# A change to a kernel

A Trainium2 kernel in raw Bass. Each change is traced through the code before it is run; then its result is given, and at the end why.

## The inputs

The reference program's inputs, by name, type and shape:

~~~text
x: float32 [2, 256, 128]
ctx_1024: float32 [2, 512, 128]
L0_attn_sink_bias: float32 []
L0_attn_Wq: float32 [128, 128]
L0_attn_bq: float32 [128]
L0_attn_Wk: float32 [32, 128]
L0_attn_bk: float32 [32]
L0_attn_Wv: float32 [32, 128]
L0_attn_bv: float32 [32]
L0_attn_Wo: float32 [128, 128]
L0_attn_bo: float32 [128]
L0_xattn_Wq: float32 [128, 128]
L0_xattn_Wk: float32 [128, 128]
L0_xattn_Wv: float32 [128, 128]
L0_xattn_Wo: float32 [128, 128]
L0_ffn_router_weight: float32 [8, 128]
L0_ffn_router_bias: float32 [8]
L0_ffn_gate_up_proj: float32 [8, 128, 512]
L0_ffn_gate_up_bias: float32 [8, 512]
L0_ffn_down_proj: float32 [8, 256, 128]
L0_ffn_down_bias: float32 [8, 128]
~~~

## The kernel

This version passes the check below.

~~~python
import numpy as np
import concourse.bass as bass
from concourse import mybir
from contextlib import ExitStack
P = 128
B, S, D = 2, 256, 128
T = B * S
NT = T // P
SK = 512
NKT = SK // P
H1, KV, HD1, WIN = 8, 2, 16, 32
H2, HD2 = 16, 8
NE, FI = 8, 256
NC = FI // P
TERMS = 6
SLOTS = 8
NPARTS = 3
NPAIR = H2 // 2
QUADS = 4
UNITS = B * QUADS
STEPS = 4 * UNITS
LAG2 = 8
LAGV = 2
RING = 4
LAST = STEPS + LAG2 + LAGV + 1
NX = B * NE
AHEAD = 4
FFN_FROM = STEPS
EPS = 1e-5
ONES2 = float(np.uint32(0x3F803F80).view(np.float32))
MASKED = -1e30
STRIP = (P, P + WIN)
HB = (4, 3)
VC = 2 * HD1
Q_PARTS = (0, 0, 0, 1, 1, 2)
K_PARTS = (0, 1, 2, 0, 1, 0)
PACK1 = dict(ident=P, wq=P, wk=P, wv=P, bq=1, bk=1, sink=1, head=H1, wo=P, bv=P, bo=D)
PACK2 = dict(wq=P, wk=P, wv=P, wo=P, wr=NE, br=NE, gub=4 * NE, iota=NE)
def columns(pack):
    at, out = 0, {}
    for name, n in pack.items():
        out[name] = (at, at + n)
        at += n
    return out, at
def build(nc, x, ctxT, pack1, pack2, maskc, gu, dn, db, out):
    fp32, bf16, u32 = mybir.dt.float32, mybir.dt.bfloat16, mybir.dt.uint32
    ALU, ACT, AX = mybir.AluOpType, mybir.ActivationFunctionType, mybir.AxisListType
    c1, n1 = columns(PACK1)
    c2, n2 = columns(PACK2)
    with ExitStack() as ctx:
        def sb(name, shape, dt=fp32):
            return ctx.enter_context(nc.sbuf_tensor(name, shape, dt))
        def sem(name):
            return ctx.enter_context(nc.semaphore(name))
        xs = sb("xs", [P, NT, D])
        xbo = sb("xbo", [P, NT, D])
        w1 = sb("w1", [P, n1])
        w2 = sb("w2", [P, n2])
        msk = sb("msk", [P, 4 * P + 3 * STRIP[1] + P], bf16)
        ctx_sb = sb("ctx_sb", [P, B * SK])
        db_sb = sb("db_sb", [NE, D])
        stats = sb("stats", [P, 3, NT, 6])
        mv = sb("mv", [P, 3, NT, 2])
        veps = sb("veps", [P, 3, NT])
        mhalf = sb("mhalf", [P, NT])
        rstd = sb("rstd", [P, 3, NT])
        xn = sb("xn", [P, 3, NT, D])
        xnT = sb("xnT", [P, 3, T])
        qT = sb("qT", [P, T])
        kT = sb("kT", [P, T])
        vpad = sb("vpad", [P, NT, H1, VC])
        vspill = sb("vspill", [WIN, B, H1, VC])
        negm1 = sb("negm1", [P, NT, H1])
        rmax1 = sb("rmax1", [P, NT, H1])
        sums1 = sb("sums1", [P, NT, H1])
        esink = sb("esink", [P, NT, H1])
        den1 = sb("den1", [P, NT, H1])
        rden1 = sb("rden1", [P, NT, H1])
        pT1 = sb("pT1", [P, 2, H1, P])
        pTs = sb("pTs", [WIN, H1, WIN])
        oT1 = sb("oT1", [P, 2, P])
        x1 = sb("x1", [P, NT, D])
        kparts = sb("kparts", [P, SLOTS, B * SK], bf16)
        qparts = sb("qparts", [P, SLOTS, T], bf16)
        kst = sb("kst", [P, NPAIR, B * SK], bf16)
        qst = sb("qst", [P, NPAIR, B, 2, S], bf16)
        vaug = sb("vaug", [P, B * NKT, H2, 32])
        m2 = sb("m2", [P, NT, H2])
        nmr = sb("nmr", [P, 2, 2, 2, 2])
        nmq = sb("nmq", [P, 2, 2, 2, HD2, 2], bf16)
        nmp = sb("nmp", [4 * HD2, 2, S], bf16)
        pT2 = sb("pT2", [P, RING, 4, S])
        kres = pT2[:, :, :, :].rearrange("p a b c -> p (a b c)")[:, 2 * H1 * STRIP[1]:2 * H1 * STRIP[1] + B * SK]
        pn1 = pT2[:, :, :, :].rearrange("p a b c -> p (a b c)")[:, 0:2 * H1 * STRIP[1]].rearrange("p (n h j) -> p n h j", n=2, h=H1)
        big = sb("big", [P, 14 * T])
        oq = sb("oq", [P, 2, S])
        rs2 = sb("rs2", [P, NT, H2])
        o2 = xs
        o2T = sb("o2T", [P, T])
        x2 = sb("x2", [P, NT, D])
        lg = sb("lg", [P, NT, NE])
        lmax = sb("lmax", [P, NT])
        ex = sb("ex", [P, NT, NE])
        esum = sb("esum", [P, NT])
        rsum = sb("rsum", [P, NT])
        sc = sb("sc", [P, NT, NE])
        top = sb("top", [P, NT, 8])
        topi = sb("topi", [P, NT, 8], u32)
        topf = sb("topf", [P, NT, 8])
        hit = sb("hit", [P, 2, NT, NE])
        hw = sb("hw", [P, 2, NT, NE])
        cw = sb("cw", [P, NT, NE])
        cwT = sb("cwT", [NE, T])
        cwh = sb("cwh", [P, NT, NE])
        bup = sb("bup", [P, 4 * NE])
        spare = big
        g1, th, u1, u3, gu3 = (spare[:, 2 * S * k:2 * S * (k + 1)].rearrange("p (n t) -> p n t", n=2) for k in range(5))
        act_sb = spare[:, 10 * S:10 * S + AHEAD * NC * S].rearrange("p (n c t) -> p n c t", n=AHEAD, c=NC)
        qres = spare[:, H1 * T + 2 * H1 * STRIP[1]:H1 * T + 2 * H1 * STRIP[1] + T]
        kexp = spare[:, 0:H1 * T].rearrange("p (h t) -> p h t", h=H1)
        p1 = spare[:, H1 * T:H1 * T + 2 * H1 * STRIP[1]].rearrange("p (n h j) -> p n h j", n=2, h=H1)
        wexp = sb("wexp", [P, NE * 2 * FI + NE * NC * D])
        gu_sb = wexp[:, 0:NE * 2 * FI].rearrange("p (e n) -> p e n", e=NE)
        dn_sb = wexp[:, NE * 2 * FI:].rearrange("p (e c d) -> p e c d", e=NE, c=NC)
        acc = xbo
        wcol = lambda name: w1[:, c1[name][0]:c1[name][1]]
        xcol = lambda name: w2[:, c2[name][0]:c2[name][1]]
        identf = wcol("ident")
        mask_at = (msk[:, 0:4 * P], msk[:, 4 * P:4 * P + 3 * STRIP[1]])
        identb = msk[:, 4 * P + 3 * STRIP[1]:]
        ps = ctx.enter_context(nc.psum_tensor("ps", [P, 8, 512], fp32))
        psb = lambda b: ps[:, b, :]
        d_x, d_w1, d_msk, d_ctx, d_w2, d_gu, d_dn = (sem(n) for n in
                                                     ("d_x", "d_w1", "d_msk", "d_ctx", "d_w2", "d_gu", "d_dn"))
        d_kst = [sem(f"d_kst{u}") for u in range(QUADS)]
        d_qst = [sem(f"d_qst{k}") for k in range(B * NPAIR)]
        d_nm = [sem(f"d_nm{u}") for u in range(UNITS)]
        d_out = sem("d_out")
        zeroed = sem("zeroed")
        ones_ready = sem("ones_ready")
        vzeroed = sem("vzeroed")
        chain = sem("chain")
        kmid_ready = sem("kmid_ready")
        var_ready, rstd_ready, xn_ready, xbo_ready = sem("var_ready"), sem("rstd_ready"), sem("xn_ready"), sem("xbo_ready")
        xnT_ps, xnT_ready = sem("xnT_ps"), sem("xnT_ready")
        kv2_ps = sem("kv2_ps")
        khi_ready, kres_ready, kparts_ready, vaug_ready = (sem("khi_ready"), sem("kres_ready"), sem("kparts_ready"), sem("vaug_ready"))
        qkv1_ps = sem("qkv1_ps")
        qT_ready, kT_ready, kexp_ready, vpad_ready = sem("qT_ready"), sem("kT_ready"), sem("kexp_ready"), sem("vpad_ready")
        s1_ps, negm1_ready, p1_ready, esink_ready, pn1_ready = (sem("s1_ps"), sem("negm1_ready"), sem("p1_ready"), sem("esink_ready"), sem("pn1_ready"))
        spill_ready = sem("spill_ready")
        pT1_ps, pT1a_ready, pT1b_ready = sem("pT1_ps"), sem("pT1a_ready"), sem("pT1b_ready")
        q2_ps, qhi_ready, qres_ready, qparts_ready = sem("q2_ps"), sem("qhi_ready"), sem("qres_ready"), sem("qparts_ready")
        s2_ps, m2_ready = sem("s2_ps"), sem("m2_ready")
        gu3_ready, th_ready, u3_ready, bup_ready = sem("gu3_ready"), sem("th_ready"), sem("u3_ready"), sem("bup_ready")
        nmq_ready = sem("nmq_ready")
        m7_full, m7_read = sem("m7_full"), sem("m7_read")
        st_ps, p2_ready = sem("st_ps"), sem("p2_ready")
        pv_step, oq_ready, oqT_ps, o2_ready = sem("pv_step"), sem("oq_ready"), sem("oqT_ps"), sem("o2_ready")
        lg_ps, lg_ready, ex_ready, cw_ready = sem("lg_ps"), sem("lg_ready"), sem("ex_ready"), sem("cw_ready")
        cwT_ps, cwT_ready, db_ps, acc_ready = sem("cwT_ps"), sem("cwT_ready"), sem("db_ps"), sem("acc_ready")
        g_ps, u_ps, g1_ready, sg_ready, u1_ready = sem("g_ps"), sem("u_ps"), sem("g1_ready"), sem("sg_ready"), sem("u1_ready")
        u2_ready, glu_ready, act_ready, dn_ps, dn_used = (sem("u2_ready"), sem("glu_ready"), sem("act_ready"), sem("dn_ps"), sem("dn_used"))
        block = ctx.enter_context(nc.Block())
        turned_at = lambda g: (g - LAG2 - LAGV - 4) // 4 if g >= LAG2 + LAGV + 4 and (g - LAG2 - LAGV) % 4 == 0 else None
        def uses_at(g):
            out = [("o1", 3), ("y1", 3)] if g == 3 else []
            if g % 4 == 0 and 4 <= g < STEPS + 4:
                out.append(("maxima", g // 4 - 1))
            if turned_at(g) is not None:
                out.append(("outputs", turned_at(g)))
            return out + [u for at, u in ((5, ("xn2", 1)), (6, ("q2", 1)), (27, ("o2T", 0)), (29, ("y2", 0)), (31, ("xn3", 0)),
                                          (33, ("router", 0)), (35, ("cwT", 0)), (37, ("bias", 0))) if at == g]
        chunk_at = {**{FFN_FROM + n: n for n in range(NC * AHEAD)}, **{41: 8, 43: 9}}
        CHUNKS_IN_STEPS = len(chunk_at)
        LATE = {10: ("o2T", 1), 11: ("y2", 1), 14: ("xn3", 1), 15: ("router", 1), 20: ("cwT", 1), 21: ("bias", 1)}
        Y2_CHUNK, ROUTER_CHUNK = (n for n in sorted(LATE) if LATE[n][0] in ("y2", "router"))
        USES = [("q1", 0), ("o1", 0), ("y1", 0), ("o1", 1), ("y1", 1), ("xn2", 0), ("q2", 0), ("o1", 2), ("y1", 2)] + [u for g in range(LAST + 1) for u in uses_at(g)] + [LATE[n] for n in sorted(LATE)]
        use = {u: k for k, u in enumerate(USES)}
        heads_of_bank = lambda k: [(i, min(i + HB[k], H1)) for i in range(0, H1, HB[k])]
        s1_bank = lambda t: (0, 2, 0, 4)[t]
        M7 = 7
        unit = lambda u: (u // QUADS, u % QUADS)
        @block.sync
        def _(sp):
            sp.dma_start(xs[:, :, :], x.rearrange("(t p) d -> p t d", p=P)).then_inc(d_x, 16)
            sp.dma_start(w1[:, :], pack1).then_inc(d_w1, 16)
            sp.dma_start(msk[:, :], maskc).then_inc(d_msk, 16)
            sp.dma_start(gu_sb[:, :, :], gu.rearrange("e p n -> p e n")).then_inc(d_gu, 16)
            sp.dma_start(dn_sb[:, :, :, :], dn.rearrange("e (c p) d -> p e c d", p=P)).then_inc(d_dn, 16)
            sp.dma_start(db_sb[:, :], db).then_inc(d_dn, 16)
            sp.wait_ge(khi_ready, 2)
            sp.wait_ge(kmid_ready, 1)
            sp.wait_ge(kparts_ready, 4)
            sp.wait_ge(ones_ready, 1)
            for pair in range(NPAIR):
                sp.dma_start(kst[:, pair, :], kparts[2 * pair * HD2:2 * (pair + 1) * HD2, :, :]).then_inc(d_kst[pair // 2], 16)
            def stack_queries(b, pairs):
                sp.wait_ge(qparts_ready, 2 * (b + 1))
                sp.wait_ge(m7_read, use["q2", b] + 1)
                sp.wait_ge(ones_ready, 2)
                sp.wait_ge(zeroed, 4)
                for pair in pairs:
                    for s in range(2):
                        h = 2 * pair + s
                        sp.dma_start(qst[64 * s:64 * (s + 1), pair, b, s, :],
                                     qparts[h * HD2:(h + 1) * HD2, :, b * S:(b + 1) * S]).then_inc(d_qst[b * NPAIR + pair], 16)
            def stack_maxima(u):
                b, quad = unit(u)
                sp.wait_ge(m7_read, use["maxima", u] + 1)
                for s in range(2):
                    sp.dma_start(qst[64 * s + TERMS:64 * (s + 1):SLOTS, 2 * quad:2 * quad + 2, b, s, :],
                                 nmp[2 * HD2 * s:2 * HD2 * (s + 1), u % 2, :]).then_inc(d_nm[u], 16)
            stack_queries(0, range(NPAIR))
            stack_maxima(0)
            stack_maxima(1)
            stack_queries(1, range(0, 4))
            stack_maxima(2)
            stack_queries(1, range(4, NPAIR))
            for u in range(3, UNITS):
                stack_maxima(u)
            for b in range(B):
                sp.wait_ge(acc_ready, 2 * (b + 1))
                sp.dma_start(out[b * S:(b + 1) * S, :].rearrange("(t p) d -> p t d", p=P), acc[:, 2 * b:2 * b + 2, :]).then_inc(d_out, 16)
            sp.wait_ge(d_out, 16 * B)
        def gate_times_up(pool, n):
            pool.wait_ge(g1_ready, n + 1)
            pool.wait_ge(u3_ready, n + 1)
            if n >= 2:
                pool.wait_ge(act_ready, n - 1)
            nc.gpsimd.tensor_tensor(gu3[:, n % 2, :], g1[:, n % 2, :], u3[:, n % 2, :], ALU.mult).then_inc(gu3_ready, 1)
        @block.gpsimd
        def _(pool):
            nc.gpsimd.memset(mhalf[:, :], -0.5).then_inc(zeroed, 1)
            nc.gpsimd.memset(vaug[:, :, :, :], 0.0).then_inc(zeroed, 1)
            pool.wait_ge(var_ready, 1)
            pool.wait_ge(zeroed, 2)
            nc.gpsimd.tensor_tensor(rstd[:, 0, :], veps[:, 0, :], mhalf[:, :], ALU.pow).then_inc(rstd_ready, 1)
            nc.gpsimd.memset(vaug[:, :, :, HD2:HD2 + 1], 1.0).then_inc(zeroed, 1)
            nc.gpsimd.memset(kparts[:, TERMS:SLOTS, :].rearrange("p a b -> p (a b)").bitcast(fp32), ONES2).then_inc(ones_ready, 1)
            nc.gpsimd.memset(qparts[:, TERMS:SLOTS, :].rearrange("p a b -> p (a b)").bitcast(fp32), 0.0).then_inc(ones_ready, 1)
            nc.gpsimd.memset(nmq[:, :, :, :, :, :].rearrange("p a b c d e -> p (a b c d e)").bitcast(fp32), 0.0).then_inc(ones_ready, 1)
            nc.gpsimd.memset(qst[:, :, :, :, :].rearrange("p a b c d -> p (a b c d)").bitcast(fp32), 0.0).then_inc(zeroed, 1)
            pool.wait_ge(d_x, 16)
            pool.wait_ge(d_w1, 16)
            nc.gpsimd.tensor_tensor(xbo[:, :, :], xs[:, :, :], wcol("bo").unsqueeze(1).to_broadcast([P, NT, D]), ALU.add).then_inc(xbo_ready, 1)
            pool.wait_ge(kres_ready, 1)
            nc.gpsimd.tensor_copy(kparts[:, 1, :], kres[:, :]).then_inc(kmid_ready, 1)
            nc.gpsimd.tensor_copy(kparts[:, 4, :], kres[:, :]).then_inc(kparts_ready, 1)
            pool.wait_ge(kmid_ready, 1)
            nc.gpsimd.tensor_tensor(kparts[:, 2, :], kres[:, :], kparts[:, 1, :], ALU.subtract).then_inc(kparts_ready, 1)
            pool.wait_ge(d_w2, 16)
            nc.gpsimd.tensor_scalar(bup[:, :], xcol("gub"), 1.0, None, ALU.add).then_inc(bup_ready, 1)
            for k, (n, b) in enumerate(((1, 0), (1, 1), (2, 0), (2, 1))):
                if k == 3:
                    for chunk in range(Y2_CHUNK):
                        gate_times_up(pool, chunk)
                pool.wait_ge(var_ready, 2 + k)
                nc.gpsimd.tensor_tensor(rstd[:, n, 2 * b:2 * b + 2], veps[:, n, 2 * b:2 * b + 2], mhalf[:, 0:2], ALU.pow).then_inc(rstd_ready, 1)
            for n in range(Y2_CHUNK, NX * NC):
                gate_times_up(pool, n)
        @block.scalar
        def _(act):
            act.dma_start(ctx_sb[:, :], ctxT).then_inc(d_ctx, 16)
            act.dma_start(w2[:, :], pack2).then_inc(d_w2, 16)
            act.wait_ge(xnT_ps, 1)
            nc.scalar.activation(xnT[:, 0, :], psb(6), ACT.Copy).then_inc(xnT_ready, 1)
            act.wait_ge(qkv1_ps, 1)
            nc.scalar.activation(kT[:, :], psb(0), ACT.Identity, bias=wcol("bk")).then_inc(kT_ready, 1)
            def context_keys():
                act.wait_ge(kv2_ps, 1)
                for c in range(2):
                    nc.scalar.activation(kparts[:, 0, c * 512:(c + 1) * 512], psb(5 + c), ACT.Copy).then_inc(khi_ready, 1)
            def context_values():
                act.wait_ge(khi_ready, 2)
                for j, term in enumerate((3, 5)):
                    nc.scalar.activation(kparts[:, term, :], kparts[:, 0, :], ACT.Copy).then_inc(kparts_ready, 1)
                act.wait_ge(kv2_ps, 2)
                act.wait_ge(zeroed, 3)
                for c in range(2):
                    nc.scalar.activation(vaug[:, 4 * c:4 * c + 4, :, 0:HD2],
                                         psb(5 + c).rearrange("p (t h d) -> p t h d", t=4, d=HD2), ACT.Copy).then_inc(vaug_ready, 1)
            def softmax1(t):
                k = t % 2
                act.wait_ge(negm1_ready, t + 1)
                for i, (h0, h1) in enumerate(heads_of_bank(k)):
                    for h in range(h0, h1):
                        src = ps[:, s1_bank(t) + i, (h - h0) * STRIP[k]:(h - h0 + 1) * STRIP[k]]
                        if t >= 2 and h == 0:
                            act.wait_ge(pn1_ready, t - 1)
                        nc.scalar.activation(p1[:, k, h, 0:STRIP[k]], src, ACT.Exp, bias=negm1[:, t, h:h + 1],
                                             accum_out=sums1[:, t, h:h + 1]).then_inc(p1_ready, 1)
                nc.scalar.activation(esink[:, t, :], negm1[:, t, :], ACT.Exp, bias=wcol("sink")).then_inc(esink_ready, 1)
            def pT1_half(t):
                act.wait_ge(pT1_ps, t + 1)
                if t >= 2:
                    act.wait_ge(m7_full, use["o1", t - 2] + 1)
                nc.scalar.activation(pT1[:, t % 2, 0:4, :], psb(s1_bank(t)).rearrange("p (h q) -> p h q", h=4), ACT.Copy).then_inc(pT1a_ready, 1)
            def turn1(t):
                act.wait_ge(m7_full, use["o1", t] + 1)
                nc.scalar.activation(oT1[:, t % 2, :], ps[:, M7, 0:P], ACT.Copy).then_inc(m7_read, 1)
            def single(kind, b):
                k = use[kind, b]
                cols = slice(b * S, (b + 1) * S)
                if kind in ("xn2", "o2T", "xn3"):
                    dst = {"xn2": xnT[:, 1, cols], "o2T": o2T[:, cols], "xn3": xnT[:, 2, cols]}[kind]
                    act.wait_ge(m7_full, k + 1)
                    nc.scalar.activation(dst, ps[:, M7, 0:S], ACT.Copy).then_inc(m7_read, 1)
                if kind == "q2":
                    act.wait_ge(m7_full, k + 1)
                    nc.scalar.activation(qparts[:, 0:3, cols], ps[:, M7, 0:S].unsqueeze(1).to_broadcast([P, 3, S]), ACT.Copy).then_inc(qhi_ready, 1)
                if kind == "router":
                    act.wait_ge(lg_ready, b + 1)
                    nc.scalar.activation(ex[:, 2 * b:2 * b + 2, :], lg[:, 2 * b:2 * b + 2, :], ACT.Exp).then_inc(ex_ready, 1)
            softmax1(0)
            context_keys()
            softmax1(1)
            pT1_half(0)
            turn1(0)
            context_values()
            pT1_half(1)
            turn1(1)
            single("xn2", 0)
            single("q2", 0)
            softmax1(2)
            pT1_half(2)
            turn1(2)
            softmax1(3)
            def exponentials(g):
                if g >= RING:
                    act.wait_ge(pv_step, g - RING + 1)
                for pair in range(2):
                    n = 2 * g + pair
                    act.wait_ge(st_ps, n + 1)
                    nc.scalar.activation(pT2[:, g % RING, 2 * pair:2 * pair + 2, :],
                                         psb(4 + n % 2).rearrange("p (s q) -> p s q", s=2), ACT.Exp,
                                         scale=float(HD2) ** -0.5).then_inc(p2_ready, 1)
            def out_quad(u):
                act.wait_ge(pv_step, 4 * u + 4)
                if u >= 2:
                    act.wait_ge(m7_full, use["outputs", u - 2] + 1)
                nc.scalar.activation(oq[:, u % 2, :], ps[:, 6, 0:S], ACT.Copy).then_inc(oq_ready, 1)
            def expert_half(n):
                bias_u = bup[:, 4 * (n // NC % NE) + NC + n % NC:4 * (n // NC % NE) + NC + n % NC + 1]
                act.wait_ge(u_ps, n + 1)
                if n == 0:
                    act.wait_ge(bup_ready, 1)
                if n >= 2:
                    act.wait_ge(u3_ready, n - 1)
                nc.scalar.activation(u1[:, n % 2, :], ps[:, 2 + n % 2, 0:S], ACT.Identity, bias=bias_u).then_inc(u1_ready, 1)
                act.wait_ge(g1_ready, n + 1)
                if n >= 2:
                    act.wait_ge(act_ready, n - 1)
                nc.scalar.activation(th[:, n % 2, :], g1[:, n % 2, :], ACT.Tanh, scale=0.5 * 1.702).then_inc(th_ready, 1)
            for g in range(LAST + 1):
                if LAG2 <= g < STEPS + LAG2:
                    exponentials(g - LAG2)
                if g == 2:
                    pT1_half(3)
                if g == 3:
                    turn1(3)
                if g >= LAG2 + LAGV and (g - LAG2 - LAGV) % 4 == 3:
                    out_quad((g - LAG2 - LAGV) // 4)
                for kind, k in uses_at(g):
                    if kind not in ("maxima", "outputs", "o1", "y1"):
                        single(kind, k)
                if g in chunk_at:
                    expert_half(chunk_at[g])
            for n in range(CHUNKS_IN_STEPS, NX * NC):
                if n in LATE:
                    single(*LATE[n])
                expert_half(n)
        @block.vector
        def _(dve):
            links = [0]
            def link(ins):
                links[0] += 1
                ins.then_inc(chain, 1)
                dve.wait_ge(chain, links[0])
            def moments(n, src, tiles):
                for t in tiles:
                    links[0] += 1
                    nc.vector.bn_stats(stats[:, n, t, :], src[:, t, :]).then_inc(chain, 1)
                dve.wait_ge(chain, links[0])
                for t in tiles:
                    last = nc.vector.bn_aggr(mv[:, n, t, :], stats[:, n, t, :])
                link(last)
                tt = slice(tiles[0], tiles[-1] + 1)
                nc.vector.tensor_scalar(veps[:, n, tt], mv[:, n, tt, 1], EPS, None, ALU.add).then_inc(var_ready, 1)
            def normalise(n, src, tiles, k):
                dve.wait_ge(rstd_ready, k)
                for t in tiles:
                    nc.vector.tensor_scalar(xn[:, n, t, :], src[:, t, :], mv[:, n, t, 0:1], rstd[:, n, t:t + 1],
                                            ALU.subtract, ALU.mult).then_inc(xn_ready, 1)
            tiles_of = lambda b: range(2 * b, 2 * b + 2)
            nc.vector.memset(vpad[:, :, :, :], 0.0).then_inc(vzeroed, 1)
            nc.vector.memset(vspill[:, :, :, :], 0.0).then_inc(vzeroed, 1)
            dve.wait_ge(d_x, 16)
            moments(0, xs, range(NT))
            normalise(0, xs, range(NT), 1)
            dve.wait_ge(d_w1, 16)
            dve.wait_ge(m7_full, use["q1", 0] + 1)
            nc.vector.tensor_scalar(qT[:, :], psb(M7), wcol("bq"), float(HD1) ** -0.5, ALU.add, ALU.mult).then_inc(m7_read, 1)
            dve.wait_ge(kT_ready, 1)
            def spread_keys(b):
                cols = slice(b * S, (b + 1) * S)
                for h in range(H1):
                    nc.vector.tensor_scalar(kexp[:, h, cols], kT[:, cols], w1[:, c1["head"][0] + h:c1["head"][0] + h + 1], None, ALU.mult).then_inc(kexp_ready, 1)
            by_pair = lambda v: v.rearrange("p h c -> p (h c)").rearrange("p (g k d) -> p g k d", k=4, d=HD1)[:, :, 0:4:3, :]
            rows = lambda v: v.rearrange("p (g r d) -> p g r d", r=2, d=HD1)
            spread_keys(0)
            dve.wait_ge(qkv1_ps, 2)
            dve.wait_ge(vzeroed, 2)
            for b in range(B):
                nc.vector.tensor_tensor(by_pair(vspill[:, b, :, :]), rows(ps[0:WIN, 2, b * P:(b + 1) * P]), rows(wcol("bv")[0:WIN]), ALU.add).then_inc(vpad_ready, 1)
            for t in range(NT):
                nc.vector.tensor_tensor(by_pair(vpad[:, t, :, :]), rows(ps[:, 5, t * P:(t + 1) * P]), rows(wcol("bv")), ALU.add).then_inc(vpad_ready, 1)
            def context_keys():
                dve.wait_ge(khi_ready, 2)
                link(nc.vector.tensor_tensor(kres[:, 0:512], psb(5), kparts[:, 0, 0:512], ALU.subtract))
                nc.vector.tensor_tensor(kres[:, 512:1024], psb(6), kparts[:, 0, 512:1024], ALU.subtract).then_inc(kres_ready, 1)
            def maxima1(t):
                k = t % 2
                dve.wait_ge(s1_ps, t + 1)
                if k == 0:
                    link(nc.vector.tensor_reduce(rmax1[:, t, :], ps[:, s1_bank(t):s1_bank(t) + 2, :].rearrange("p b (h j) -> p (b h) j", h=4), AX.X, ALU.max))
                else:
                    a = s1_bank(t)
                    nc.vector.tensor_reduce(rmax1[:, t, 0:6].rearrange("p (b h) -> p b h", b=2),
                                            ps[:, a:a + 2, 0:3 * STRIP[1]].rearrange("p b (h j) -> p b h j", h=3), AX.X, ALU.max)
                    link(nc.vector.tensor_reduce(rmax1[:, t, 6:8], ps[:, a + 2, 0:2 * STRIP[1]].rearrange("p (h j) -> p h j", h=2), AX.X, ALU.max))
                nc.vector.tensor_scalar(negm1[:, t, :], rmax1[:, t, :], wcol("sink"), -1.0, ALU.max, ALU.mult).then_inc(negm1_ready, 1)
            def normalise_p(t):
                k = t % 2
                dve.wait_ge(p1_ready, H1 * (t + 1))
                dve.wait_ge(esink_ready, t + 1)
                link(nc.vector.tensor_tensor(den1[:, t, :], sums1[:, t, :], esink[:, t, :], ALU.add))
                link(nc.vector.reciprocal(rden1[:, t, :], den1[:, t, :]))
                if t >= 2:
                    dve.wait_ge(pT1_ps, t - 1)
                nc.vector.tensor_tensor(pn1[:, k, :, 0:STRIP[k]], p1[:, k, :, 0:STRIP[k]],
                                        rden1[:, t, :].unsqueeze(2).to_broadcast([P, H1, STRIP[k]]), ALU.mult).then_inc(pn1_ready, 1)
                if k == 1:
                    dve.wait_ge(pn1_ready, t + 1)
                    if t == 3:
                        dve.wait_ge(m7_full, use["o1", 1] + 1)
                    nc.vector.transpose(pTs[:, :, :], pn1[0:WIN, 1, :, 0:WIN]).then_inc(spill_ready, 1)
            def pT1_half(t):
                dve.wait_ge(pT1_ps, t + 1)
                if t >= 2:
                    dve.wait_ge(m7_full, use["o1", t - 2] + 1)
                nc.vector.tensor_copy(pT1[:, t % 2, 4:8, :], psb(s1_bank(t) + 1).rearrange("p (h q) -> p h q", h=4)).then_inc(pT1b_ready, 1)
            def residual1(t):
                dve.wait_ge(m7_full, use["y1", t] + 1)
                dve.wait_ge(xbo_ready, 1)
                nc.vector.tensor_tensor(x1[:, t, :], ps[:, M7, P:2 * P], xbo[:, t, :], ALU.add).then_inc(m7_read, 1)
            def single(kind, b):
                k = use[kind, b]
                cols = slice(b * S, (b + 1) * S)
                tt = slice(2 * b, 2 * b + 2)
                if kind == "q2":
                    dve.wait_ge(qhi_ready, b + 1)
                    link(nc.vector.tensor_tensor(qres[:, cols], ps[:, M7, 0:S], qparts[:, 0, cols], ALU.subtract))
                    nc.vector.tensor_copy(qparts[:, 3, cols], qres[:, cols]).then_inc(qparts_ready, 1)
                    nc.vector.tensor_copy(qparts[:, 4, cols], qres[:, cols]).then_inc(qparts_ready, 1)
                    dve.wait_ge(qparts_ready, 2 * b + 1)
                    nc.vector.tensor_tensor(qparts[:, 5, cols], qres[:, cols], qparts[:, 3, cols], ALU.subtract).then_inc(m7_read, 1)
                if kind == "y2":
                    dve.wait_ge(m7_full, k + 1)
                    nc.vector.tensor_tensor(x2[:, tt, :], ps[:, M7, 0:S].rearrange("p (t d) -> p t d", t=2), x1[:, tt, :], ALU.add).then_inc(m7_read, 1)
                    dve.wait_ge(m7_read, k + 1)
                    moments(2, x2, tiles_of(b))
                if kind == "router":
                    dve.wait_ge(m7_full, k + 1)
                    br = xcol("br").unsqueeze(1).to_broadcast([P, 2, NE])
                    nc.vector.tensor_tensor(lg[:, tt, :], ps[:, M7, 0:2 * NE].rearrange("p (t e) -> p t e", e=NE), br, ALU.add).then_inc(m7_read, 1)
                    dve.wait_ge(m7_read, k + 1)
                    link(nc.vector.tensor_reduce(lmax[:, tt], lg[:, tt, :], AX.X, ALU.max))
                    nc.vector.tensor_tensor(lg[:, tt, :], lg[:, tt, :], lmax[:, tt].unsqueeze(2).to_broadcast([P, 2, NE]), ALU.subtract).then_inc(lg_ready, 1)
                if kind == "cwT":
                    dve.wait_ge(m7_full, k + 1)
                    nc.vector.tensor_copy(cwT[:, cols], ps[0:NE, M7, 0:S]).then_inc(m7_read, 1)
                if kind == "bias":
                    dve.wait_ge(m7_full, k + 1)
                    nc.vector.tensor_tensor(acc[:, tt, :], ps[:, M7, 0:S].rearrange("p (t d) -> p t d", t=2), x2[:, tt, :], ALU.add).then_inc(m7_read, 1)
            def top_two(b):
                tt = slice(2 * b, 2 * b + 2)
                dve.wait_ge(ex_ready, b + 1)
                link(nc.vector.tensor_reduce(esum[:, tt], ex[:, tt, :], AX.X, ALU.add))
                link(nc.vector.reciprocal(rsum[:, tt], esum[:, tt]))
                link(nc.vector.tensor_tensor(sc[:, tt, :], ex[:, tt, :], rsum[:, tt].unsqueeze(2).to_broadcast([P, 2, NE]), ALU.mult))
                for t in tiles_of(b):
                    last = nc.vector.max(top[:, t, :], sc[:, t, :])
                link(last)
                for t in tiles_of(b):
                    last = nc.vector.max_index(topi[:, t, :], top[:, t, :], sc[:, t, :])
                link(last)
                link(nc.vector.tensor_copy(topf[:, tt, :], topi[:, tt, :]))
                iota = xcol("iota").unsqueeze(1).to_broadcast([P, 2, NE])
                for k in range(2):
                    last = nc.vector.tensor_tensor(hit[:, k, tt, :], iota, topf[:, tt, k:k + 1].to_broadcast([P, 2, NE]), ALU.is_equal)
                link(last)
                for k in range(2):
                    last = nc.vector.tensor_tensor(hw[:, k, tt, :], hit[:, k, tt, :], top[:, tt, k:k + 1].to_broadcast([P, 2, NE]), ALU.mult)
                link(last)
                nc.vector.tensor_tensor(cw[:, tt, :], hw[:, 0, tt, :], hw[:, 1, tt, :], ALU.add).then_inc(cw_ready, 1)
                dve.wait_ge(cw_ready, b + 1)
                link(nc.vector.tensor_scalar(cwh[:, tt, :], cw[:, tt, :], 0.5, None, ALU.mult))
            maxima1(0)
            spread_keys(1)
            maxima1(1)
            context_keys()
            normalise_p(0)
            pT1_half(0)
            normalise_p(1)
            residual1(0)
            pT1_half(1)
            residual1(1)
            dve.wait_ge(m7_read, use["y1", 1] + 1)
            moments(1, x1, tiles_of(0))
            normalise(1, x1, tiles_of(0), 2)
            maxima1(2)
            single("q2", 0)
            normalise_p(2)
            maxima1(3)
            pT1_half(2)
            residual1(2)
            def split_max(u):
                b, quad = unit(u)
                m = m2[:, 2 * b:2 * b + 2, 4 * quad:4 * quad + 4].rearrange("p i (g s) -> p i s g", s=2)
                k = u % 2
                if u >= 2:
                    dve.wait_ge(m7_full, use["maxima", u - 2] + 1)
                else:
                    dve.wait_ge(ones_ready, 3)
                link(nc.vector.tensor_scalar(nmq[:, k, :, :, 0, :], m, -1.0, None, ALU.mult))
                for i in range(2):
                    last = nc.vector.scalar_tensor_tensor(nmr[:, k, i, :, :], m[:, i, :, :], -1.0, nmq[:, k, i, :, 0, :], ALU.mult, ALU.subtract)
                link(last)
                link(nc.vector.tensor_copy(nmq[:, k, :, :, 1, :], nmr[:, k, :, :, :]))
                nc.vector.tensor_tensor(nmq[:, k, :, :, 2, :], nmr[:, k, :, :, :], nmq[:, k, :, :, 1, :], ALU.subtract).then_inc(nmq_ready, 1)
            def max_rows(u):
                dve.wait_ge(m7_full, use["maxima", u] + 1)
                if u >= 2:
                    dve.wait_ge(d_nm[u - 2], 16 * 2)
                nc.vector.tensor_copy(nmp[:, u % 2, :], ps[0:4 * HD2, M7, 0:S]).then_inc(m7_read, 1)
            def head_outputs(u):
                b, quad = unit(u)
                dve.wait_ge(m7_full, use["outputs", u] + 1)
                o = ps[:, M7, 0:S].rearrange("p (i k c) -> p i k c", i=2, c=32)
                link(nc.vector.reciprocal(rs2[:, 2 * b:2 * b + 2, 4 * quad:4 * quad + 4], o[:, :, :, HD2]))
                nc.vector.tensor_tensor(o2[:, 2 * b:2 * b + 2, 32 * quad:32 * quad + 32].rearrange("p i (k d) -> p i k d", d=HD2),
                                        o[:, :, :, 0:HD2],
                                        rs2[:, 2 * b:2 * b + 2, 4 * quad:4 * quad + 4].unsqueeze(3).to_broadcast([P, 2, 4, HD2]),
                                        ALU.mult).then_inc(m7_read, 1)
            def expert_half(n):
                bias_g = w2[:, c2["gub"][0] + 4 * (n // NC % NE) + n % NC:c2["gub"][0] + 4 * (n // NC % NE) + n % NC + 1]
                dve.wait_ge(g_ps, n + 1)
                nc.vector.tensor_scalar(g1[:, n % 2, :], ps[:, n % 2, 0:S], bias_g, 7.0, ALU.add, ALU.min).then_inc(g1_ready, 1)
                dve.wait_ge(u1_ready, n + 1)
                nc.vector.tensor_scalar(u3[:, n % 2, :], u1[:, n % 2, :], -6.0, 8.0, ALU.max, ALU.min).then_inc(u3_ready, 1)
                if n >= 1:
                    activate(n - 1)
            def expert_chunk(n):
                expert_half(n)
                if n % NC == NC - 1 and n // NC >= AHEAD:
                    combine(n // NC - AHEAD)
            def activate(n):
                m, c = n // NC, n % NC
                dve.wait_ge(gu3_ready, n + 1)
                dve.wait_ge(th_ready, n + 1)
                if m >= AHEAD and c == 0:
                    dve.wait_ge(dn_ps, m - AHEAD + 1)
                nc.vector.scalar_tensor_tensor(act_sb[:, m % AHEAD, c, :], th[:, n % 2, :], 1.0, gu3[:, n % 2, :], ALU.add, ALU.mult).then_inc(act_ready, 1)
            def combine(m):
                b, e = m // NE, m % NE
                dve.wait_ge(dn_ps, m + 1)
                if e == 0:
                    dve.wait_ge(m7_read, use["bias", b] + 1)
                else:
                    dve.wait_ge(dn_used, 2 * (m - b))
                for t in tiles_of(b):
                    nc.vector.scalar_tensor_tensor(acc[:, t, :], ps[:, 4 + m % 2, (t % 2) * D:(t % 2 + 1) * D], cwh[:, t, e:e + 1], acc[:, t, :],
                                                   ALU.mult, ALU.add).then_inc(acc_ready if e == NE - 1 else dn_used, 1)
            for g in range(LAST + 1):
                if g < STEPS:
                    b, quad = unit(g // 4)
                    qt, pair = 2 * b + g % 4 // 2, 2 * quad + g % 2
                    dve.wait_ge(s2_ps, g + 1)
                    nc.vector.tensor_reduce(m2[:, qt, 2 * pair:2 * pair + 2], ps[:, 2 * (g % 2):2 * (g % 2) + 2, :], AX.X, ALU.max).then_inc(m2_ready, 1)
                    if g % 4 == 3:
                        dve.wait_ge(m2_ready, g + 1)
                        split_max(g // 4)
                if g == 1:
                    normalise_p(3)
                if g == 2:
                    pT1_half(3)
                if g == 3:
                    residual1(3)
                    dve.wait_ge(m7_read, use["y1", 3] + 1)
                    moments(1, x1, tiles_of(1))
                if g == 4:
                    normalise(1, x1, tiles_of(1), 3)
                for kind, k in uses_at(g):
                    if kind == "maxima":
                        max_rows(k)
                    elif kind == "outputs":
                        head_outputs(k)
                    elif kind not in ("o1", "y1"):
                        single(kind, k)
                if g == 30:
                    normalise(2, x2, tiles_of(0), 4)
                if g == 34:
                    top_two(0)
                if g in chunk_at:
                    expert_chunk(chunk_at[g])
            for n in range(CHUNKS_IN_STEPS, NX * NC):
                if n in LATE:
                    single(*LATE[n])
                expert_chunk(n)
                if n == Y2_CHUNK:
                    normalise(2, x2, tiles_of(1), 5)
                if n == ROUTER_CHUNK:
                    top_two(1)
            activate(NX * NC - 1)
            for m in range(NX - AHEAD, NX):
                combine(m)
        @block.tensor
        def _(pe):
            mm = nc.tensor.matmul
            pe.wait_ge(d_w1, 16)
            for t in range(NT):
                pe.wait_ge(xn_ready, t + 1)
                last = nc.tensor.transpose(ps[:, 6, t * P:(t + 1) * P], xn[:, 0, t, :], identf)
            last.then_inc(xnT_ps, 1)
            pe.wait_ge(xnT_ready, 1)
            mm(psb(M7), wcol("wq"), xnT[:, 0, :], start=True, stop=True).then_inc(m7_full, 1)
            mm(psb(0), wcol("wk"), xnT[:, 0, :], start=True, stop=True).then_inc(qkv1_ps, 1)
            for t in range(NT):
                mm(ps[:, 5, t * P:(t + 1) * P], xnT[:, 0, t * P:(t + 1) * P], wcol("wv"), start=True, stop=True)
            for b in range(B):
                k0 = b * S + P - WIN
                last = mm(ps[0:WIN, 2, b * P:(b + 1) * P], xnT[:, 0, k0:k0 + WIN], wcol("wv"), start=True, stop=True)
            last.then_inc(qkv1_ps, 1)
            def context_keys():
                pe.wait_ge(d_ctx, 16)
                pe.wait_ge(d_w2, 16)
                pe.wait_ge(vpad_ready, B + NT)
                for c in range(2):
                    last = mm(psb(5 + c), xcol("wk"), ctx_sb[:, c * 512:(c + 1) * 512], start=True, stop=True)
                last.then_inc(kv2_ps, 1)
            def context_values():
                pe.wait_ge(kres_ready, 1)
                for k in range(B * NKT):
                    last = mm(ps[:, 5 + k // 4, (k % 4) * P:(k % 4 + 1) * P], ctx_sb[:, k * P:(k + 1) * P], xcol("wv"), start=True, stop=True)
                last.then_inc(kv2_ps, 1)
            def strip_scores(t):
                k, a = t % 2, s1_bank(t)
                key0 = (t // 2) * S + (P - WIN if k else 0)
                if t == 2:
                    pe.wait_ge(pT1a_ready, 1)
                    pe.wait_ge(pT1b_ready, 1)
                if t == 3:
                    pe.wait_ge(p1_ready, 2 * H1)
                    pe.wait_ge(vaug_ready, 2)
                for i, (h0, h1) in enumerate(heads_of_bank(k)):
                    n = (h1 - h0) * STRIP[k]
                    mm(ps[:, a + i, 0:n], identb, mask_at[k][:, 0:n], start=True, stop=False)
                    last = mm(ps[:, a + i, 0:n].rearrange("p (h j) -> p h j", h=h1 - h0), qT[:, t * P:(t + 1) * P],
                              kexp[:, h0:h1, key0:key0 + STRIP[k]], start=False, stop=True)
                last.then_inc(s1_ps, 1)
            def strip_transposes(t):
                k, a = t % 2, s1_bank(t)
                pe.wait_ge(pn1_ready, t + 1)
                for h in range(H1):
                    last = nc.tensor.transpose(ps[:, a + h // 4, (h % 4) * P:(h % 4 + 1) * P], pn1[:, k, h, STRIP[k] - P:STRIP[k]], identf)
                last.then_inc(pT1_ps, 1)
            def strip_output(t):
                k = t % 2
                pe.wait_ge(pT1a_ready, t + 1)
                pe.wait_ge(pT1b_ready, t + 1)
                pe.wait_ge(m7_read, use["o1", t])
                if k == 1:
                    pe.wait_ge(spill_ready, t // 2 + 1)
                for odd in range(2):
                    for r in range(0, P, VC):
                        h = 2 * (r // VC) + odd
                        last = mm(ps[r:r + VC, M7, 0:P], vpad[:, t, h, :], pT1[:, k, h, :], start=not odd, stop=bool(odd) and k == 0)
                if k == 1:
                    for odd in range(2):
                        for r in range(0, P, VC):
                            h = 2 * (r // VC) + odd
                            last = mm(ps[r:r + VC, M7, 0:WIN], vspill[:, t // 2, h, :], pTs[:, h, :], start=False, stop=bool(odd))
                last.then_inc(m7_full, 1)
                pe.wait_ge(m7_read, use["y1", t])
                mm(ps[:, M7, P:2 * P], oT1[:, k, :], wcol("wo"), start=True, stop=True).then_inc(m7_full, 1)
            def single(kind, b):
                k = use[kind, b]
                pe.wait_ge(m7_read, k)
                two = range(2)
                at = lambda j: ps[:, M7, j * P:(j + 1) * P]
                if kind == "xn2":
                    pe.wait_ge(xn_ready, NT + 2 * b + 2)
                    last = [nc.tensor.transpose(at(j), xn[:, 1, 2 * b + j, :], identf) for j in two][-1]
                if kind == "q2":
                    last = mm(ps[:, M7, 0:S], xcol("wq"), xnT[:, 1, b * S:(b + 1) * S], start=True, stop=True)
                if kind == "maxima":
                    pe.wait_ge(nmq_ready, b + 1)
                    last = [mm(ps[0:4 * HD2, M7, j * P:(j + 1) * P], nmq[:, b % 2, j, :, :, :].rearrange("p s j g -> p (s j g)"), identb,
                               start=True, stop=True) for j in two][-1]
                if kind == "outputs":
                    pe.wait_ge(oq_ready, b + 1)
                    last = [nc.tensor.transpose(at(j), oq[:, b % 2, j * P:(j + 1) * P], identf) for j in two][-1]
                if kind == "o2T":
                    last = [nc.tensor.transpose(at(j), o2[:, 2 * b + j, :], identf) for j in two][-1]
                if kind == "y2":
                    last = [mm(at(j), o2T[:, (2 * b + j) * P:(2 * b + j + 1) * P], xcol("wo"), start=True, stop=True) for j in two][-1]
                if kind == "xn3":
                    pe.wait_ge(xn_ready, 2 * NT + 2 * b + 2)
                    last = [nc.tensor.transpose(at(j), xn[:, 2, 2 * b + j, :], identf) for j in two][-1]
                if kind == "router":
                    last = [mm(ps[:, M7, j * NE:(j + 1) * NE], xnT[:, 2, (2 * b + j) * P:(2 * b + j + 1) * P], xcol("wr"), start=True, stop=True) for j in two][-1]
                if kind == "cwT":
                    pe.wait_ge(cw_ready, b + 1)
                    last = [nc.tensor.transpose(ps[0:NE, M7, j * P:(j + 1) * P], cw[:, 2 * b + j, :], identf) for j in two][-1]
                if kind == "bias":
                    pe.wait_ge(d_dn, 32)
                    last = [mm(at(j), cwT[:, (2 * b + j) * P:(2 * b + j + 1) * P], db_sb[:, :], start=True, stop=True) for j in two][-1]
                last.then_inc(m7_full, 1)
            pe.wait_ge(d_msk, 16)
            pe.wait_ge(m7_read, use["q1", 0] + 1)
            pe.wait_ge(kexp_ready, H1)
            strip_scores(0)
            pe.wait_ge(vpad_ready, B)
            strip_scores(1)
            context_keys()
            strip_transposes(0)
            strip_output(0)
            context_values()
            strip_transposes(1)
            strip_output(1)
            pe.wait_ge(kexp_ready, B * H1)
            strip_scores(2)
            single("xn2", 0)
            single("q2", 0)
            strip_scores(3)
            strip_transposes(2)
            strip_output(2)
            def row_scores(g):
                b, quad = unit(g // 4)
                qt, pair = g % 4 // 2, 2 * quad + g % 2
                if g >= 2:
                    pe.wait_ge(m2_ready, g - 1)
                else:
                    pe.wait_ge(pT1a_ready, 3 - g)
                    pe.wait_ge(pT1b_ready, 3 - g)
                for s in range(2):
                    last = mm(psb(2 * (g % 2) + s), qst[:, pair, b, s, qt * P:(qt + 1) * P], kst[:, pair, b * SK:(b + 1) * SK], start=True, stop=True)
                last.then_inc(s2_ps, 1)
            def key_scores(g):
                b, quad = unit(g // 4)
                k0 = b * SK + g % 4 * P
                for pair in range(2):
                    n = 2 * g + pair
                    if n >= 2:
                        pe.wait_ge(p2_ready, n - 1)
                    else:
                        pe.wait_ge(pT1a_ready, NT)
                        pe.wait_ge(pT1b_ready, NT)
                    mm(psb(4 + n % 2), kst[:, 2 * quad + pair, k0:k0 + P], qst[:, 2 * quad + pair, b, :, :],
                       start=True, stop=True).then_inc(st_ps, 1)
            def weighted_values(g):
                b, quad = unit(g // 4)
                step = g % 4
                if step == 0:
                    if g >= 4:
                        pe.wait_ge(oq_ready, g // 4)
                pe.wait_ge(p2_ready, 2 * g + 2)
                for k in range(4):
                    last = mm(ps[32 * k:32 * k + 32, 6, 0:S], vaug[:, b * NKT + step, 4 * quad + k, :], pT2[:, g % RING, k, :],
                              start=(step == 0), stop=(step == NKT - 1))
                last.then_inc(pv_step, 1)
            def up(n):
                m, c = n // NC, n % NC
                b, e = m // NE, m % NE
                if n >= 2:
                    pe.wait_ge(g1_ready, n - 1)
                else:
                    pe.wait_ge(m2_ready, STEPS)
                mm(ps[:, n % 2, 0:S], gu_sb[:, e, c * P:(c + 1) * P], xnT[:, 2, b * S:(b + 1) * S], start=True, stop=True).then_inc(g_ps, 1)
                if n >= 2:
                    pe.wait_ge(u1_ready, n - 1)
                mm(ps[:, 2 + n % 2, 0:S], gu_sb[:, e, FI + c * P:FI + (c + 1) * P], xnT[:, 2, b * S:(b + 1) * S], start=True, stop=True).then_inc(u_ps, 1)
            def down(m):
                b, e = m // NE, m % NE
                pe.wait_ge(act_ready, NC * (m + 1))
                if m < 2:
                    pe.wait_ge(d_dn, 32)
                    pe.wait_ge(p2_ready, 2 * STEPS)
                if m >= 2:
                    if (m - 2) % NE == NE - 1:
                        pe.wait_ge(acc_ready, 2 * ((m - 2) // NE + 1))
                    else:
                        pe.wait_ge(dn_used, 2 * (m - 1 - (m - 2) // NE))
                for j in range(2):
                    for c in range(NC):
                        last = mm(ps[:, 4 + m % 2, j * D:(j + 1) * D], act_sb[:, m % AHEAD, c, j * P:(j + 1) * P], dn_sb[:, e, c, :],
                                  start=(c == 0), stop=(c == NC - 1))
                last.then_inc(dn_ps, 1)
            def chunk(n):
                if n % NC == 0 and n // NC >= AHEAD:
                    down(n // NC - AHEAD)
                up(n)
            for g in range(LAST + 1):
                if g < STEPS:
                    if g % 4 == 0:
                        pe.wait_ge(d_kst[g // 4 % QUADS], 16 * 2)
                    if g % 4 < 2:
                        pe.wait_ge(d_qst[2 * (g // 4) + g % 2], 16 * 2)
                    row_scores(g)
                if g == 2:
                    strip_transposes(3)
                if g == 3:
                    strip_output(3)
                if LAG2 <= g < STEPS + LAG2:
                    if (g - LAG2) % 4 == 0:
                        pe.wait_ge(d_nm[(g - LAG2) // 4], 16 * 2)
                    key_scores(g - LAG2)
                if LAG2 + LAGV <= g < STEPS + LAG2 + LAGV:
                    weighted_values(g - LAG2 - LAGV)
                for kind, k in uses_at(g):
                    if kind not in ("o1", "y1"):
                        single(kind, k)
                if g == FFN_FROM:
                    pe.wait_ge(d_gu, 16)
                if g in chunk_at:
                    chunk(chunk_at[g])
            for n in range(CHUNKS_IN_STEPS, NX * NC):
                if n in LATE:
                    single(*LATE[n])
                chunk(n)
            for m in range(NX - AHEAD, NX):
                down(m)
def kernel(**inputs):
    import ml_dtypes
    import concourse.bacc as bacc
    from concourse.bass_utils import run_bass_kernel_spmd
    a = {k: np.asarray(v) for k, v in inputs.items()}
    f32 = np.float32
    rows = lambda v: np.broadcast_to(v.reshape(1, -1), (P, v.size))
    heads = np.zeros((P, H1), f32)
    for h in range(H1):
        heads[h * HD1:(h + 1) * HD1, h] = 1
    rep = lambda w: np.repeat(w.reshape(KV, 1, HD1, -1), H1 // KV, axis=1).reshape(P, -1)
    pack1 = dict(wq=a["L0_attn_Wq"].T, wk=rep(a["L0_attn_Wk"]).T, wv=rep(a["L0_attn_Wv"]).T, wo=a["L0_attn_Wo"].T,
                 ident=np.eye(P, dtype=f32), bq=a["L0_attn_bq"].reshape(P, 1), bk=rep(a["L0_attn_bk"]),
                 sink=rows(a["L0_attn_sink_bias"]), bv=rows(rep(a["L0_attn_bv"])), bo=rows(a["L0_attn_bo"]), head=heads)
    pack2 = dict(wq=a["L0_xattn_Wq"].T, wk=a["L0_xattn_Wk"].T, wv=a["L0_xattn_Wv"].T, wo=a["L0_xattn_Wo"].T,
                 wr=a["L0_ffn_router_weight"].T, br=rows(a["L0_ffn_router_bias"]),
                 gub=a["L0_ffn_gate_up_bias"].reshape(4 * NE, P).T, iota=rows(np.arange(NE, dtype=f32)))
    q, j = np.arange(P)[:, None], np.arange(STRIP[1])[None, :]
    first = (j[:, :P] <= q) & (j[:, :P] > q - WIN)
    second = (j - WIN <= q) & (j > q)
    masks = [np.tile(np.where(ok, 0.0, MASKED), (1, n)) for ok, n in ((first, HB[0]), (second, HB[1]))]
    maskc = np.concatenate(masks + [np.eye(P)], axis=1).astype(ml_dtypes.bfloat16)
    arrays = dict(
        x=a["x"].reshape(T, D), ctxT=a["ctx_1024"].reshape(B * SK, D).T,
        pack1=np.concatenate([pack1[k] for k in PACK1], axis=1), pack2=np.concatenate([pack2[k] for k in PACK2], axis=1),
        maskc=maskc, gu=a["L0_ffn_gate_up_proj"], dn=a["L0_ffn_down_proj"], db=a["L0_ffn_down_bias"])
    arrays = {k: np.ascontiguousarray(v) for k, v in arrays.items()}
    nc = bacc.Bacc("TRN2", target_bir_lowering=False, num_devices=1)
    args = [nc.dram_tensor(k, v.shape, mybir.dt.from_np(v.dtype), kind="ExternalInput").ap() for k, v in arrays.items()]
    out = nc.dram_tensor("out", (T, D), mybir.dt.float32, kind="ExternalOutput").ap()
    build(nc, *args, out)
    r = run_bass_kernel_spmd(nc, [arrays], core_ids=[0])
    return r.results[0]["out"].reshape(B, S, D)
~~~

## The check

Each version is built for the chip and then run in the instruction-level simulator with its race detector on. The run must end, and the outputs must be finite and agree with the reference within bounds. A version can fail by a data race, a semaphore race, a deadlock, NaN or inf, wrong values, a read of memory that it has not written, or a refusal by the build. The simulator fills memory that was never written with NaN and refuses most reads of bytes that still belong to an earlier tile. The race detector takes semaphore waits and drains, with what follows from them, as order. Queue order serves between TensorE's matmuls and transposes, except in the row-tile case below; on another engine it does not order a compute instruction's write after an earlier compute instruction's read, whatever the distance. It also counts as data races, when nothing orders them, two engines on one PSUM bank and 32-partition quadrant, reads included; two matmuls from different row tiles of one tiling mode into one bank and quadrant; and two Pool instructions in which different Q7 cores both read or both write the same 16 partitions, the cores being counted from each operand's start partition. A wait on an engine's compute instruction covers its earlier compute instructions. Most reads of SBUF or PSUM bytes last written under another tensor's name are refused, padding included.

## Change 1, to the kernel above

~~~diff
--- before.py
+++ after.py
@@ -171,9 +171,9 @@
                 out.append(("outputs", turned_at(g)))
             return out + [u for at, u in ((5, ("xn2", 1)), (6, ("q2", 1)), (27, ("o2T", 0)), (29, ("y2", 0)), (31, ("xn3", 0)),
                                           (33, ("router", 0)), (35, ("cwT", 0)), (37, ("bias", 0))) if at == g]
-        chunk_at = {**{FFN_FROM + n: n for n in range(NC * AHEAD)}, **{41: 8, 43: 9}}
+        chunk_at = {**{FFN_FROM + n: n for n in range(NC * AHEAD)}, **{40:8,41:9,42:10,43:11}}
         CHUNKS_IN_STEPS = len(chunk_at)
-        LATE = {10: ("o2T", 1), 11: ("y2", 1), 14: ("xn3", 1), 15: ("router", 1), 20: ("cwT", 1), 21: ("bias", 1)}
+        LATE = {12: ("o2T", 1), 13: ("y2", 1), 16: ("xn3", 1), 17: ("router", 1), 22: ("cwT", 1), 23: ("bias", 1)}
         Y2_CHUNK, ROUTER_CHUNK = (n for n in sorted(LATE) if LATE[n][0] in ("y2", "router"))
         USES = [("q1", 0), ("o1", 0), ("y1", 0), ("o1", 1), ("y1", 1), ("xn2", 0), ("q2", 0), ("o1", 2), ("y1", 2)] + [u for g in range(LAST + 1) for u in uses_at(g)] + [LATE[n] for n in sorted(LATE)]
         use = {u: k for k, u in enumerate(USES)}
~~~

### Trace

1. Hunk, `chunk_at`: chunks 8 to 11 now run at g = 40, 41, 42, 43; before, 8 and 9 ran at 41 and 43. `CHUNKS_IN_STEPS` goes from 10 to 12. Hunk, `LATE`: all six late uses of bank 7 for batch 1 move two chunks later: o2T 12, y2 13, xn3 16, router 17, cwT 22, bias 23. `Y2_CHUNK` becomes 13 and `ROUTER_CHUNK` 17. Touched: banks 0 to 5 and 7, `act_sb`, `xnT[:, 2]`, and `m7_full`, `m7_read`, `dn_ps`, `gu3_ready`.

2. Numbers: STEPS = 32, LAST = 43, NX = 16, NC = 2, AHEAD = 4. The in-loop chunks are 0 to 11, and the tail runs 12 to 31. Every LATE key is at least 12, so no late use is skipped. USES keeps its order, since outputs 7 falls at g = 42, before o2T at chunk 12.

3. Does the earlier `down(0)` collide with scores in banks 4 and 5? It runs at g = 40, after `key_scores(31)` at g = 39. It waits `p2_ready` at 64, reached by `exponentials(31)`, which needs `pv_step` 28 from `weighted_values(27)` at g = 37, besides its waits on `st_ps`. `act_ready` 2 comes from `activate(1)` at DVE g = 34. The wait on `p2_ready` closes the bank question.

4. Does `act_sb` reuse stall? `activate(8)` runs inside DVE `expert_half(9)` at g = 41 and waits `dn_ps` 1, given by PE at g = 40. `activate(10)` runs at g = 43 and waits `dn_ps` 2, from `down(1)` at g = 42. `down(1)` needs `act_ready` 4, long reached. `combine(0)` at g = 41 needs bias 0, read at g = 37; `combine(1)` at g = 43 needs `dn_used` 2. No cycle appears.

5. At g = 42 PE first does outputs 7, needing `oq_ready` 8. ACT gives it in `out_quad(7)` at g = 41, after `pv_step` 32 from PE g = 41. DVE reads bank 7 in `head_outputs(7)` before its chunk 10. The three engines agree.

6. Pool: at k = 3 it runs `gate_times_up` 0 to 12, then waits `var_ready` 5. Gate 12 needs `g1_ready` and `u3_ready` 13 (DVE chunk 12) and `act_ready` 11 (`activate(10)` in half 11). DVE raises `var_ready` to 5 in y2 before chunk 13; half 13 needs `gu3_ready` 13, available. `normalise` follows with `rstd_ready` 5. This closes by count.

7. Who feeds the first chunk of batch 1? In `up(n)`, m = n // 2 and b = m // 8, so n = 16 gives b = 1 and reads `xnT[:, 2, 256:512]`. The sole writer is ACT's `single("xn3", 1)`: it waits `m7_full`, copies bank 7 and increments `m7_read`.

8. PE's order at n = 16 is now `single("xn3", 1)`, whose transposes end in `m7_full`, then `chunk(16)` = `down(4)` and `up(16)`. Its waits on the way are: `m7_read` at use["xn3", 1], meaning the use before it (y2); `xn_ready` 12; `act_ready` 10; `dn_used` 2*(4-1-0) = 6; then `g1_ready` 15. The first gate matmul follows. None names the ACT copy.

9. Could one imply it? `g1_ready` 15 is DVE half 14. DVE half 14 needs `u1_ready` 15, from ACT half 14, for its later part. ACT's copy stands after its half 15 and before its half 16. So even `u1_ready` 15, which comes only before the second matmul of `up(16)`, precedes the copy. Before the change, xn3 stood at 14 and router at 15; PE's router wait `pe.wait_ge(m7_read, k)` covered the copy before `up(16)`. Now router stands at 17, after `up(16)`.

10. The finding: ACT writes `xnT[:, 2, 256:512]` and PE reads it with no order. The Trainium skill's overview says that engines run in parallel and meet only through semaphores. On an early read the bytes have never been written, so NaN might also flow, but the missing order holds on every schedule.

11. Remaining places: DVE router at 17 gives `lg_ready` 2, and ACT's exponential feeds `top_two(1)` after chunk 17. cwT at 22 waits `cw_ready` 2. bias at 23 precedes `combine(8)` at DVE chunk 25, which waits `m7_read` past bias and uses the `cwh` written after 17. All are ordered.

12. Weighing: no deadlock and no bank conflict is found. The unordered xn3 copy against `up(16)` is certain; a NaN read is a timing-dependent second form of the same fault. The forecast is a data race on `xnT`.

Verdict before the run: it fails with a data race (chance of passing: 4 in 100).

### Result

The version read memory that it had not written, or went out of bounds.

~~~text
RuntimeError: Attempt to read data for sbuf tensor xnT (id: 19) accessed memory that's uninitialized
~~~

## Trying a fix

Steps 7 to 10 already found this fault. The message's tensor `xnT` is read by `up(16)`, columns 256 to 511 of `xnT[:, 2]`, before ACT's `single("xn3", 1)` writes them. TensorE needs a wait on that copy's `m7_read` increment before the first gate matmul.

~~~diff
--- before.py
+++ after.py
@@ -788,4 +788,6 @@
                 else:
                     pe.wait_ge(m2_ready, STEPS)
+                if n == NE * NC:
+                    pe.wait_ge(m7_read, use["xn3", 1] + 1)
                 mm(ps[:, n % 2, 0:S], gu_sb[:, e, c * P:(c + 1) * P], xnT[:, 2, b * S:(b + 1) * S], start=True, stop=True).then_inc(g_ps, 1)
                 if n >= 2:
~~~

The wait counts ACT's copy, so every batch 1 gate and up matmul follows it in queue order. ACT reaches the copy after half 15, whose matmuls are already issued, and `m7_full` comes from transposes before `chunk(16)`, so no cycle forms. The next `m7_read` increment, from the router, is ordered after this wait. Batch 0 is covered by maxima 7 at g = 32. The remaining risk is a second fault from the moved chunks; the recount finds none. Chance of passing: 93 in 100.

The patched version passed the check.

The run confirms that, with a wait for the copy before `up(16)`'s gate matmul, the check finds no second fault; the patched version was not run on a chip. The patch cures the fault. Both hunks of the change stay, and they were run only together. `down(4)`, which stands ahead of the wait, may still overlap ACT's copy. Batch 0 needs no mending, since maxima 7 at g = 32 already waits for its copy.

## Why change 1 failed

The deciding rule, from the Trainium skill's overview, is that engines run in parallel and synchronize only through semaphores. Before the change, with `14: ("xn3", 1), 15: ("router", 1)`, PE's router use executed `pe.wait_ge(m7_read, k)` ahead of batch 1's first chunk, and that count included ACT's copy. After the change that wait stands at 17, behind `up(16)`, and no other wait covers the copy, so a chip running the changed version could read stale SBUF; this was not run.

The trace in hindsight. Steps 7 to 9 found the cause. The ranking in steps 10 and 12 was wrong: "a NaN read is a timing-dependent second form of the same fault". It was assumed, without comparing release times, that the missing order would be reported before the read itself failed.

The printed waits suggest which side comes first, though they do not order the two. Step 9 noted that the copy stands after ACT's half 15, but did not go on to that half's own `act.wait_ge(g1_ready, n + 1)`, which is 16, and `act.wait_ge(act_ready, n - 1)`, which is 14. Of `g1_ready`, the first matmul of PE's `up(16)` needs only 15, and of `act_ready`, `down(4)` ahead of it needs only 10. The read is thus likely released first, and step 7 had already named a sole writer. The check refuses this matmul's read of unwritten bytes, so NaN does not get to flow here, as step 10 supposed it might.

One wait for the copy removed both forms of the fault in the patched version.

To carry over. When a producer and the later use whose wait covered it are moved against a fixed consumer, check that the covering wait still precedes the consumer. If it does not, and nothing else orders a consumer on another engine after the producer, the consumer's engine needs a wait that covers the producer ahead of the consumer, a new one or the covering wait moved back, whatever the timing. Where the bytes have no earlier writer, compare what releases each side to forecast the message, because this check refuses most early first reads, such as this matmul's, as uninitialized.
